# A change to a kernel

A Trainium2 kernel in raw Bass. Each change is traced through the code before it is run; then its result is given, and at the end why.

## The inputs

From the reference program:

~~~python
kernel_name = 'mk_xattn_ffn_d2_seqx_r8_c9b1b0'
~~~

The reference program's inputs, by name, type and shape:

~~~text
x: float32 [4, 512, 128]
ctx_768: float32 [4, 77, 96]
L0_xattn_Wq: float32 [128, 128]
L0_xattn_bq: float32 [128]
L0_xattn_Wk: float32 [96, 128]
L0_xattn_bk: float32 [128]
L0_xattn_Wv: float32 [96, 128]
L0_xattn_bv: float32 [128]
L0_xattn_Wo: float32 [128, 128]
L0_xattn_bo: float32 [128]
L0_ffn_Ws1: float32 [128, 64]
L0_ffn_Ws2: float32 [64, 128]
L0_ffn_W1: float32 [8, 128, 64]
L0_ffn_W2: float32 [8, 64, 128]
L0_ffn_Wr: float32 [128, 8]
L1_xattn_Wq: float32 [128, 128]
L1_xattn_bq: float32 [128]
L1_xattn_Wk: float32 [96, 128]
L1_xattn_bk: float32 [128]
L1_xattn_Wv: float32 [96, 128]
L1_xattn_bv: float32 [128]
L1_ffn_Ws: float32 [128, 8]
L1_ffn_bs: float32 [8]
L1_ffn_W1: float32 [8, 128, 512]
L1_ffn_b1: float32 [8, 512]
L1_ffn_W2: float32 [8, 512, 128]
L1_ffn_b2: float32 [8, 128]
~~~

## The kernel

This version passes the check below. Parts that the changes do not touch are left out, as marked.

~~~python
from contextlib import ExitStack
import numpy as np
import concourse.bass as bass
from concourse import mybir
F32 = mybir.dt.float32
BF16 = mybir.dt.bfloat16
F16 = mybir.dt.float16
I32 = mybir.dt.int32
U16 = mybir.dt.uint16
ALU = mybir.AluOpType
ACT = mybir.ActivationFunctionType
X = mybir.AxisListType.X
P = 128
B, T, D = 4, 512, 128
J = T // P
NT = B * J
NK, DC = 77, 96
H = 16
HD = D // H
HK = H * NK
G = 4
GH = H // G
GK = GH * NK
GC = -(-GK // P)
CW = -(-GK // GC)
CH = G * GC
WINDOW = max(c * CW % NK for c in range(GC)) + CW
GD = GH * HD
E, F = 8, 512
FC = F // P
CAP = B * T // E
SH = CAP // P
F0 = 64
EPS = 1e-5
CLAMP = 1e4
PART_MAX = 256.0
ROW = D + E
BITS = 30
HEAD_GROUPS = ((0, 6), (6, 6), (12, 4))
FAST, SLOTS = 2, CH
def chunk_rows(c):
    return min(CW, GK - c * CW)
def constants():
    r = np.arange(P)
    ident = np.eye(P, dtype=np.float32)
# ... lines 46 to 50 left out
    slot = np.stack([r + P * s for s in range(SH)], 1).astype(np.float32)
    c32 = np.concatenate([ident, head_mask, value_mask, slot], 1)
    prefix = (r[:, None] <= r[None]).astype(np.float32)
    same = r[:, None] // NT == r[None] // NT
    before = (same & (r[:, None] % NT < r[None] % NT)).astype(np.float32)
    ones = np.ones((P, P), np.float32)
    slots = np.broadcast_to(np.arange(CAP, dtype=np.float32), (P, CAP))
    neg = -1.0 * (np.arange(HK)[None] // NK == np.arange(H)[:, None]).astype(np.float32)
    c16 = np.ascontiguousarray(np.concatenate([ident, prefix, before, ones, slots], 1).view(np.uint16)[:, 1::2])
    neg16 = np.ascontiguousarray(neg.view(np.uint16)[:, 1::2])
    tau = r % NT
    tile_row = ((tau // J) * T + tau % J).astype(np.float32)
    own = (r[:, None] // NT == np.arange(E)[None]).astype(np.float32)
    crow = (own * tile_row[:, None]).astype(np.float16)
    step = 1 << FAST
# ... lines 66 to 69 left out
def program(nc, a, out):
    NSTEP = BITS // FAST
    K = (1 << FAST) - 1
    with ExitStack() as ctx:
        def sb(name, shape, dt=F32):
            return ctx.enter_context(nc.sbuf_tensor(name, shape, dt))
        def sem(name):
            return ctx.enter_context(nc.semaphore(name))
        gather_rows = nc.dram_tensor("gather_rows", (B * T, ROW), F32).ap()
        psum = ctx.enter_context(nc.psum_tensor("psum", [P, 8, 512], F32))
        bank = [psum[:, i, :] for i in range(8)]
        NV = GC * GD
        c32 = sb("c32", [P, P + H + NV + SH + E + GH])
        ident = c32[:, 0:P]
        head_mask = c32[:, P:P + H]
        value_mask = c32[:, P + H:P + H + NV].rearrange("p (c d) -> p c d", c=GC)
        slot_no = c32[:, P + H + NV:P + H + NV + SH]
        own = c32[:, P + H + NV + SH:P + H + NV + SH + E]
        part_mask = c32[:, P + H + NV + SH + E:]
        c16 = sb("c16", [P, 4 * P + CAP], BF16)
        neg_head = sb("neg_head", [H, HK], BF16)
        ident16, prefix, before, ones16 = (c16[:, i * P:(i + 1) * P] for i in range(4))
        slots16 = c16[:, 4 * P:4 * P + CAP]
        tile_rows = sb("tile_rows", [P, E], F16)
        bit_steps = sb("bit_steps", [P, NSTEP * K], I32)
        w_kv = sb("w_kv", [DC + 1, 4, D])
        w_q = sb("w_q", [P, 3, D])
        b_q = sb("b_q", [P, 2])
        bo_rows = sb("bo_rows", [P, D])
# ... lines 99 to 143 left out
        r1 = sb("r1", [P, 2, J])
        p1T = sb("p1T", [NK, T])
        xrow = sb("xrow", [P, 2, J, ROW])
        lg = sb("lg", [P, 2, J, E])
        lm = sb("lm", [P, 2, J])
        prob = sb("prob", [P, E, NT])
        zt = sb("zt", [P, 2, K + 1, E])
        cand = sb("cand", [P, K, E])
        ge = sb("ge", [P, K, E, NT], BF16)
        chosen = sb("chosen", [P, E, NT], BF16)
        tot16 = sb("tot16", [P, 1], BF16)
        base = sb("base", [P, 2])
        past = sb("past", [P, CAP], BF16)
        onehot = sb("onehot", [P, CAP], BF16)
        cum = sb("cum", [P, P], BF16)
        cumx = sb("cumx", [P, E, P], BF16)
        le = sb("le", [P, E, P], BF16)
# ... lines 161 to 205 left out
        lg0_ps_done, top0_done, hid_ps_done, hid_done, hid2_done = (sem(n) for n in ("lg0_ps_done", "top0_done", "hid_ps_done", "hid_done", "hid2_done"))
        ffn_ps_done, res2_done = sem("ffn_ps_done"), sem("res2_done")
        q1_ps_done, q1_done, s1_ps_done, sub1_done, exp1_done = (sem(n) for n in ("q1_ps_done", "q1_done", "s1_ps_done", "sub1_done", "exp1_done"))
        p1T_ps_done, p1T_done, o1_ps_done, res3_done, r1_done = (sem(n) for n in ("p1T_ps_done", "p1T_done", "o1_ps_done", "res3_done", "r1_done"))
        lg1_ps_done, sub2_done, exp2_done, prob_done = sem("lg1_ps_done"), sem("sub2_done"), sem("exp2_done"), sem("prob_done")
        ge_done, cnt_ps_done = sem("ge_done"), sem("cnt_ps_done")
        chosen_done, pre_ps_done, tot_done, base_ps_done, cumx_done, idx_ps_done, idx_done = (
            sem(n) for n in ("chosen_done", "pre_ps_done", "tot_done", "base_ps_done", "cumx_done", "idx_ps_done", "idx_done"))
        xinT_ps_done, xinT_done, h_ps_done, gelu_done, y_ps_done, y_done = (
            sem(n) for n in ("xinT_ps_done", "xinT_done", "h_ps_done", "gelu_done", "y_ps_done", "y_done"))
        half_set, settled = sem("half_set"), sem("settled")
        suspect_done, flag_ps_done, flag_done, turn = sem("suspect_done"), sem("flag_ps_done"), sem("flag_done"), sem("turn")
        eq_done, rank_ps_done, ld_g = sem("eq_done"), sem("rank_ps_done"), sem("ld_g")
        dve_chain, pool_chain = sem("dve_chain"), sem("pool_chain")
        def tokens(dram, b):
            return dram[b].rearrange("(p j) d -> p j d", j=J)
        PREFIX = (("fetch", 4), ("rstd0", 2), ("norm0", 1), ("turn0", 1), ("turned0", 1), ("query", 1), ("queried", 1), ("score", 3))
        NAN = PREFIX + (("nan", 6),)
        TILE = PREFIX + (
# ... lines 225 to 234 left out
        LOADS = 32
        NAN_N, TILE_N = sum(n for _, n in NAN), sum(n for _, n in TILE)
        AFTER_NAN = LOADS + NT * NAN_N
        FLAGGED = 5
        TURNS_ALL = AFTER_NAN + FLAGGED + NT * TILE_N
        class Turns:
            def __init__(self, eng, stages, name, at):
                self.eng, self.at, self.k = eng, at + sum(n for _, n in stages[:[m for m, _ in stages].index(name)]), 0
            def __call__(self, held=True):
                self.eng.wait_ge(turn, self.at + self.k)
                if not held and self.eng is nc.vector:
                    self.eng.memset(idle[:, 0:1], 0.0)
                if not held and self.eng is nc.gpsimd:
                    self.eng.tensor_tensor(idle[:, 1:2], half_neg[:, 0:1], half_neg[:, 0:1], ALU.add)
                self.k += 1
            def end(self, ins):
                ins.then_inc(turn, 1)
        arena0, arena1 = (pT[:, u].rearrange("p c t -> p (c t)") for u in range(2))
        spans = {}
# ... lines 254 to 267 left out
        def start_general(eng):
# ... lines 269 to 273 left out
            if eng is nc.sync:
                eng.wait_ge(y_done, E)
                eng.wait_ge(out_add, 16 * SH * E)
                eng.dma_start(g_w1.rearrange("p (e f) -> p e f", e=E), a["L0_ffn_W1"].rearrange("e d f -> d e f")).then_inc(turn, 16)
                eng.dma_start(g_w2, a["L0_ffn_W2"].rearrange("e f d -> f e d")).then_inc(ld_g, 16)
                eng.dma_start(bit_steps[:], a["c_bits"]).then_inc(ld_g, 16)
                eng.wait_ge(ld_g, 32)
                eng.wait_ge(turn, 16)
                for _ in range(16):
                    eng.sem_inc(turn, 1)
# ... lines 284 to 308 left out
        def layer_stats(eng, go):
            go(); go.end(eng.bn_stats(spans["stats"], spans["x"]))
            go(held=False); go.end(eng.bn_aggr(spans["mv"], spans["stats"]))
        def layer_rstd(eng, go):
            go(held=False); go.end(eng.tensor_scalar(spans["ve"], spans["mv"][:, 1:2], EPS, None, ALU.add))
            go(); go.end(eng.tensor_tensor(spans["rstd"], spans["ve"], half_neg[:, 0:1], ALU.pow))
        def normalised(eng, go, to):
            go(); go.end(eng.tensor_scalar(to, spans["x"], spans["mv"][:, 0:1], spans["rstd"], ALU.subtract, ALU.mult))
        def find_nan(eng, i):
            at = LOADS + i * NAN_N
            prefix_stages(eng, NAN, at, i)
            if eng is nc.vector:
                go = Turns(eng, NAN, "nan", at)
                w = spans["w"][:, 0:HK]
                for g, (h0, n) in enumerate(HEAD_GROUPS):
                    go(); go.end(eng.tensor_copy(w[:, h0 * NK:(h0 + n) * NK], bank[2 + g][:, 0:n * NK]))
                go(); go.end(eng.tensor_tensor(w, w, w, ALU.is_equal))
                go(); go.end(eng.tensor_reduce(spans["one"][:, 0:1], w, X, ALU.min))
                go(); go.end(eng.tensor_tensor(finite, finite, spans["one"][:, 0:1], ALU.min))
        def count_nan(eng):
            if eng is nc.vector:
                eng.wait_ge(turn, AFTER_NAN)
                eng.tensor_scalar(suspect16[:], finite, -1.0, 1.0, ALU.mult, ALU.add).then_inc(turn, 1)
                eng.wait_ge(turn, AFTER_NAN + 2)
                eng.tensor_scalar(nan_seen, bank[0][:, 0:1], 0.5, None, ALU.is_gt).then_inc(turn, 1)
                eng.wait_ge(turn, AFTER_NAN + 3)
                eng.tensor_scalar(keep, nan_seen, -1.0, 1.0, ALU.mult, ALU.add).then_inc(turn, 1)
                eng.wait_ge(turn, AFTER_NAN + 4)
                eng.tensor_scalar(uniform, nan_seen, 1.0 / NK, None, ALU.mult).then_inc(turn, 1)
            if eng is nc.tensor:
                eng.wait_ge(turn, AFTER_NAN + 1)
                eng.matmul(bank[0][:, 0:1], ones16, suspect16[:], start=True, stop=True).then_inc(turn, 1)
        def run_tile(eng, i):
            at = AFTER_NAN + FLAGGED + i * TILE_N
            prefix_stages(eng, TILE, at, i)
            def stage(name):
                return Turns(eng, TILE, name, at)
# ... lines 346 to 426 left out
                def turned(name, b, src, rows=P):
                    go = stage(name)
                    go(); go.end(eng.transpose(bank[b][0:rows, 0:P], src, ident))
                def product(name, to, lhsT, rhs):
                    go = stage(name)
                    go(); go.end(eng.matmul(to, lhsT, rhs, start=True, stop=True))
# ... lines 433 to 447 left out
                def one(name, to, src, func=ACT.Copy, **more):
                    go = stage(name)
                    go(); go.end(eng.activation(to, src, func, **more))
# ... lines 451 to 466 left out
            if eng is nc.sync:
                go = stage("store")
                go()
                eng.dma_start(out.rearrange("b (p j) d -> p b j d", j=J)[:, bass.ds(i // J, 1), bass.ds(i % J, 1), :],
                              spans["x"].rearrange("p (a b d) -> p a b d", a=1, b=1)).then_inc(turn, 16)
                eng.dma_start(gather_rows.rearrange("(b p j) n -> p b j n", b=B, j=J)[:, bass.ds(i // J, 1), bass.ds(i % J, 1), :],
                              spans["row"].rearrange("p (a b d) -> p a b d", a=1, b=1)).then_inc(turn, 16)
# ... lines 474 to 496 left out
            def stack_queries(b):
                for r, (part, split) in enumerate(((q_hi, q_hi_done), (q_hi, q_hi_done), (q_lo, q_lo_done), (q_lo, q_lo_done))):
                    if r % 2 == 0:
                        sp.wait_ge(split, b)
                    for g in range(G):
                        sp.dma_start(q_stack[r * GD:(r + 1) * GD, b, g, :],
                                     part[g * GD:(g + 1) * GD, b % 2, :]).then_inc(q_stack_done[b], 16)
# ... lines 504 to 528 left out
        def _(act):
# ... lines 530 to 534 left out
            def copy_T(n, b, ps):
                act.wait_ge(xnT_ps_done[n], b + 1)
                nc.scalar.copy(xnT[:, n, :], ps[:, :]).then_inc(xnT_done[n], 1)
# ... lines 538 to 555 left out
            def q_high(b):
                act.wait_ge(q_ps_done, b)
                if b >= 3:
                    act.wait_ge(q_stack_done[b - 2], 256)
                nc.scalar.activation(q_hi[:, b % 2, :], prep_ps[:, :], ACT.Identity, bias=b_q[:, 0:1]).then_inc(q_hi_done, 1)
            copy_T(0, 1, prep_ps)
            q_high(1)
            for ph in range(B + 3):
                b = ph
                for s in range(SLOTS):
# ... lines 566 to 611 left out
                    if 0 <= t < B and s == 0:
                        act.wait_ge(sub2_done, t + 1)
                        nc.scalar.activation(lg[:, t % 2], lg[:, t % 2], ACT.Exp).then_inc(exp2_done, 1)
            def experts(again):
                for e in range(E):
                    n = again * E + e
                    act.wait_ge(xinT_ps_done, n + 1)
                    nc.scalar.copy(xinT[:, e % 2, :], bank[e % 2][:, 0:CAP]).then_inc(xinT_done, 1)
                    if n >= 2:
                        act.wait_ge(y_ps_done, n - 1)
                    for c in range(FC):
                        act.wait_ge(h_ps_done, n * FC + c + 1)
                        nc.scalar.activation(hg[:, e % 2, c, :], bank[2 + c][:, 0:CAP], ACT.Gelu_apprx_tanh,
                                             bias=b1[:, e * FC + c:e * FC + c + 1]).then_inc(gelu_done, 1)
# ... lines 626 to 635 left out
        def _(pe):
            def transposes(n, b, ps):
                src = xrow[:, b % 2, :, 0:D] if n == 3 else xn[:, n]
                for j in range(J):
                    ins = pe.transpose(ps[:, j * P:(j + 1) * P], src[:, j, :], ident)
                ins.then_inc(xnT_ps_done[n], 1)
            def prep_T(b):
                pe.wait_ge(xn_done[0], b + 1)
                if b == 1:
                    pe.wait_ge(q4_lo_done, 2)
                if b >= 2:
                    pe.wait_ge(mT_done, b - 1)
                if b >= 3:
                    pe.wait_ge(v8_done, b - 2)
                transposes(0, b, prep_ps)
            def prep_q(b):
                pe.wait_ge(xnT_done[0], b + 1)
                pe.matmul(prep_ps[:, :], w_q[:, 0, :], xnT[:, 0, :], start=True, stop=True).then_inc(q_ps_done, 1)
# ... lines 654 to 666 left out
            def maxima_T(b, j):
                pe.wait_ge(max_done, G * (b * J + j + 1))
                if j == 0:
                    if b == 0:
                        pe.wait_ge(q_lo_done, 1)
                    pe.wait_ge(v8_done, b)
                ins = pe.transpose(mT_ps[:, j * P:(j + 1) * P], mrow[:, b % 2, j, :], ident16)
                if j == J - 1:
                    ins.then_inc(mT_ps_done, 1)
            def values(b):
                for c in range(GC):
                    o = c * CW % NK
                    ins = pe.matmul(v_ps[:, c * D:(c + 1) * D], ctxT[:, b, o:o + CW], w_kv[:, 1, :], start=True, stop=True)
                ins.then_inc(v_ps_done, 1)
            def scores_T(b, s):
                if s == 0:
                    pe.wait_ge(mT_done, b + 1)
                if b * CH + s >= 2:
                    pe.wait_ge(exp_done, b * CH + s - 1)
                c, g = s // G, s % G
                n, o = chunk_rows(c), c * CW
                pe.matmul(ST_ps[s % 2][0:n, :], k_stack[:, b, g].rearrange("p h k -> p (h k)")[:, o:o + n], q_stack[:, b, g, :],
                          start=True, stop=False)
                pe.matmul(ST_ps[s % 2][0:n, :], neg_head[:, g * GK + o:g * GK + o + n], mT[:, b % 2, :], start=False,
                          stop=True).then_inc(st_ps_done, 1)
# ... lines 692 to 735 left out
            for ph in range(B + 3):
                b = ph
                for s in range(SLOTS):
# ... lines 739 to 767 left out
                    if b == 0 and s == 9:
                        pe.wait_ge(kT_done, 1)
                        pe.wait_ge(ld_b1, 16)
                        pe.transpose(tail2_ps[:, 0:E * FC], b1_rows[:], ident[0:E * FC, 0:E * FC]).then_inc(b1_ps_done, 1)
                    if 0 <= t < B:
                        if s == 4:
# ... lines 774 to 830 left out
                        if s == 11:
                            pe.wait_ge(xnT_done[3], t + 1)
                            for j in range(J):
                                ins = pe.matmul(logits1[:, j, :], xnT[:, 3, j * P:(j + 1) * P], w_r[:, 1, :], start=True, stop=True)
                            ins.then_inc(lg1_ps_done, 1)
            def threshold(again):
                with pe.Fori(0, NSTEP) as i:
                    pe.wait_ge(ge_done, i + 1 + again * NSTEP)
                    for t in range(NT):
                        ins = pe.matmul(bank[6][:, 0:K * E].rearrange("p (k e) -> p k e", k=K), ones16, ge[:, :, :, t],
                                        start=(t == 0), stop=(t == NT - 1))
                    ins.then_inc(cnt_ps_done, 1)
            def indices(again):
                pe.wait_ge(chosen_done, again + 1)
                pe.matmul(bank[7][:, 0:P], chosen[:].rearrange("p e t -> p (e t)"), prefix, start=True, stop=True).then_inc(pre_ps_done, 1)
                pe.wait_ge(tot_done, again + 1)
                pe.matmul(bank[6][:, 0:1], before, tot16[:], start=True, stop=True).then_inc(base_ps_done, 1)
                pe.wait_ge(cumx_done, again + 1)
                for h in range(SH):
                    oh = onehot[:, h * P:(h + 1) * P]
                    for g in range(2):
                        pe.matmul(bank[2 * h + g][:, :], oh, cumx[:, 4 * g:4 * g + 4, :].rearrange("p e t -> p (e t)"), start=True, stop=True)
                    pe.matmul(bank[4 + h][:, 0:E], oh, tile_rows[:], start=True, stop=True).then_inc(idx_ps_done, 1)
            def experts(again):
                for e in range(E):
                    n = again * E + e
                    pe.wait_ge(got[e], 16 * SH * (again + 1))
                    if e >= 2:
                        pe.wait_ge(xinT_done, n - 1)
                    else:
                        pe.wait_ge(idx_done, again + 1)
                    for h in range(SH):
                        ins = pe.transpose(bank[e % 2][:, h * P:(h + 1) * P], xin[:, e, h, 0:D], ident)
                    ins.then_inc(xinT_ps_done, 1)
                    pe.wait_ge(xinT_done, n + 1)
                    pe.wait_ge(ld_w[e], 32)
                    for c in range(FC):
                        if n >= 1:
                            pe.wait_ge(gelu_done, (n - 1) * FC + c + 1)
                        pe.matmul(bank[2 + c][:, 0:CAP], w1[:, e, c * P:(c + 1) * P], xinT[:, e % 2, :], start=True,
                                  stop=True).then_inc(h_ps_done, 1)
                    if n >= 2:
                        pe.wait_ge(y_done, n - 1)
                    for h in range(SH):
                        for c in range(FC):
                            if h == 0:
                                pe.wait_ge(gelu_done, n * FC + c + 1)
                            ins = pe.matmul(bank[6 + e % 2][:, h * P:(h + 1) * P], hg[:, e % 2, c, h * P:(h + 1) * P], w2[:, e, c, :],
                                            start=(c == 0), stop=(c == FC - 1))
                    ins.then_inc(y_ps_done, 1)
# ... lines 881 to 883 left out
            pe.wait_ge(suspect_done, 1)
            pe.matmul(bank[7][0:1, 0:1], ones16[:, 0:1], suspect16[:], start=True, stop=True).then_inc(flag_ps_done, 1)
            pe.wait_ge(flag_done, 1)
            experts(0)
            with pe.If(pe.value_load(flag[0:1, 0:1], min_val=0, max_val=1) > 0):
                with pe.Fori(0, NT) as i:
                    find_nan(pe, i)
                count_nan(pe)
                with pe.Fori(0, NT) as i:
                    run_tile(pe, i)
                threshold(1)
                pe.wait_ge(eq_done, 1)
                pe.matmul(bank[6][:, 0:E * B], prefix, eqb[:], start=True, stop=True)
                pe.matmul(bank[7][:, 0:E * B], ones16, eqb[:], start=True, stop=True)
                pe.matmul(bank[7][:, E * B:E * B + E], ones16, gtb[:], start=True, stop=True).then_inc(rank_ps_done, 1)
                indices(1)
                experts(1)
        @block.vector
        def _(dve):
            count = [0]
            def settle(ins):
                count[0] += 1
                ins.then_inc(dve_chain, 1)
                dve.wait_ge(dve_chain, count[0])
            def ln_stats(n, src):
                for j in range(J):
                    ins = dve.bn_stats(stats[:, n, j, :], src[:, j, :])
                settle(ins)
                for j in range(J):
                    ins = dve.bn_aggr(mv[:, n, j, :], stats[:, n, j, :])
                ins.then_inc(var_done[n], 1)
            def ln_apply(n, b, src, dst):
                dve.wait_ge(rstd_done[n], b + 1)
                for j in range(J):
                    ins = dve.tensor_scalar(dst[:, j, :], src[:, j, :], mv[:, n, j, 0:1], rstd[:, n, j:j + 1],
                                            ALU.subtract, ALU.mult)
                ins.then_inc(xn_done[n], 1)
            def rtiles(b):
                return res[:, b * J:(b + 1) * J, :]
            def ln0(b):
                src = x[:, b * J:(b + 1) * J, :]
                dve.wait_ge(ld_x[b], 16)
                ln_stats(0, src)
                if b >= 1:
                    dve.wait_ge(xnT_ps_done[0], b)
                ln_apply(0, b, src, xn[:, 0])
            def q_low(b):
                dve.wait_ge(q_hi_done, b)
                if b >= 3:
                    dve.wait_ge(q_stack_done[b - 2], 256)
                dve.scalar_tensor_tensor(q_lo[:, b % 2, :], prep_ps[:, :], b_q[:, 0:1], q_hi[:, b % 2, :], ALU.add,
                                         ALU.subtract).then_inc(q_lo_done, 1)
            def maxima(b, j):
                for g in range(G):
                    u = (b * J + j) * G + g
                    dve.wait_ge(s_ps_done, u + 1)
                    dve.tensor_reduce(mrow[:, b % 2, j, g * GH:(g + 1) * GH], S_ps[u % 2][:, 0:GK].rearrange("p (h k) -> p h k", h=GH),
                                      X, ALU.max).then_inc(max_done, 1)
            def maxima_out(b):
                dve.wait_ge(mT_ps_done, b + 1)
                dve.tensor_copy(mT[:, b % 2, :], mT_ps).then_inc(mT_done, 1)
                dve.tensor_reduce(reach[:, b:b + 1], mrow[:, b % 2].rearrange("p j h -> p (j h)"), X, ALU.max,
                                  apply_absolute_value=True)
            def values_out(b):
                dve.wait_ge(v_ps_done, b + 1)
                for c in range(GC):
                    ins = dve.tensor_tensor(v8[0:CW, b, c], v_ps[:, c * D:(c + 1) * D].rearrange("p (g d) -> p g d", g=G),
                                            value_mask[0:CW, c, :].unsqueeze(1).broadcast_to([CW, G, GD]), ALU.mult)
                ins.then_inc(v8_done, 1)
            def normalise(b):
                dve.wait_ge(o_ps_done, b + 1)
                settle(dve.reciprocal(rden[:], den_ps[:, :]))
                dve.tensor_tensor(attT[:], O_ps[:, :], rden[:], ALU.mult).then_inc(attT_done, 1)
            with nc.allow_low_precision("a shift of the exponent that numerator and denominator share"):
# ... lines 958 to 974 left out
                dve.tensor_tensor(k_stack[:, 0], k_parts[:, :, 0, :].unsqueeze(2).broadcast_to([P, G, GH, NK]),
                                  part_mask.unsqueeze(1).unsqueeze(3).broadcast_to([P, G, GH, NK]), ALU.mult).then_inc(k_stack_done, 1)
                for u in range(2):
                    dve.wait_ge(q4_hi_done, u + 1)
# ... lines 979 to 1065 left out
                            settle(dve.tensor_reduce(lm[:, t % 2, :], l, X, ALU.add))
                            settle(dve.reciprocal(lm[:, t % 2, :], lm[:, t % 2, :]))
                            settle(dve.tensor_tensor(xrow[:, t % 2, :, D:ROW], l, lm[:, t % 2].unsqueeze(2).broadcast_to([P, J, E]), ALU.mult))
                            dve.tensor_copy(prob[:, :, t * J:(t + 1) * J].rearrange("p e j -> p j e"),
                                            xrow[:, t % 2, :, D:ROW]).then_inc(prob_done, 1)
                def threshold(again):
                    settle(dve.memset(zt[:, 0, :, :], 0.0))
                    z = zt[:, 0]
                    steps_before = count[0]
                    with dve.Fori(0, NSTEP) as i:
                        n = steps_before + 3 * i
                        dve.tensor_tensor(cand[:].bitcast(I32), z[:, 0, :].bitcast(I32).unsqueeze(1).broadcast_to([P, K, E]),
                                          bit_steps[:, 0:K].unsqueeze(2).broadcast_to([P, K, E]), ALU.bitwise_or).then_inc(dve_chain, 1)
                        dve.wait_ge(dve_chain, n + 1)
                        dve.tensor_tensor(ge[:], prob[:].unsqueeze(1).broadcast_to([P, K, E, NT]),
                                          cand[:].unsqueeze(3).broadcast_to([P, K, E, NT]), ALU.is_ge).then_inc(ge_done, 1)
                        dve.tensor_scalar(bit_steps[:, 0:K], bit_steps[:, 0:K], FAST, None, ALU.logical_shift_right)
                        dve.wait_ge(cnt_ps_done, i + 1 + again * NSTEP)
                        dve.scalar_tensor_tensor(z[:, 1:K + 1, :], bank[6][:, 0:K * E].rearrange("p (k e) -> p k e", k=K),
                                                 CAP - 0.5, cand[:], ALU.is_ge, ALU.mult).then_inc(dve_chain, 1)
                        dve.wait_ge(dve_chain, n + 2)
                        dve.tensor_reduce(zt[:, 1, 0, :], z.rearrange("p k e -> p e k"), X, ALU.max).then_inc(dve_chain, 1)
                        dve.wait_ge(dve_chain, n + 3)
                        dve.tensor_copy(z[:, 0, :], zt[:, 1, 0, :]).then_inc(settled, 1)
                        dve.wait_ge(settled, i + 1 + again * NSTEP)
                    count[0] += 3 * NSTEP
                thr = zt[:, 0, 0, :]
                def indices(again):
                    dve.wait_ge(pre_ps_done, again + 1)
                    dve.tensor_copy(tot16[:], bank[7][:, P - 1:P]).then_inc(tot_done, 1)
                    dve.wait_ge(base_ps_done, again + 1)
                    settle(dve.tensor_copy(base[:, 0:1], bank[6][:, 0:1]))
                    dve.tensor_scalar(cum[:], bank[7][:, 0:P], base[:, 0:1], None, ALU.add)
                    settle(dve.tensor_tensor(base[:, 1:2], bank[7][:, P - 1:P], base[:, 0:1], ALU.add))
                    for e in range(E):
                        dve.tensor_scalar(cumx[:, e, :], cum[:], own[:, e:e + 1], None, ALU.mult)
                    settle(dve.tensor_scalar(past[:], slots16, base[:, 1:2], None, ALU.is_ge))
                    dve.scalar_tensor_tensor(onehot[:], slots16, base[:, 0:1], past[:], ALU.is_ge, ALU.subtract).then_inc(cumx_done, 1)
                    for h in range(SH):
                        dve.wait_ge(idx_ps_done, again * SH + h + 1)
                        for g in range(2):
                            ins = dve.tensor_scalar(le[:, 4 * g:4 * g + 4, :], bank[2 * h + g][:, :].rearrange("p (e t) -> p e t", e=4),
                                                    slot_no[:, h:h + 1], None, ALU.is_le)
                        settle(ins)
                        settle(dve.tensor_reduce(pcount[:, h, :], le[:], X, ALU.add))
                        ins = dve.scalar_tensor_tensor(idx[:, h, :], pcount[:, h, :], float(J), bank[4 + h][:, 0:E],
                                                       ALU.mult, ALU.add)
                    ins.then_inc(idx_done, 1)
                def experts(again):
                    for e in range(E):
                        dve.wait_ge(y_ps_done, again * E + e + 1)
                        settle(dve.tensor_tensor(y[:, e], bank[6 + e % 2][:, 0:CAP].rearrange("p (h d) -> p h d", h=SH),
                                                 b2_rows[:, e, :].unsqueeze(1).broadcast_to([P, SH, D]), ALU.add))
                        dve.tensor_tensor(y[:, e], y[:, e], xin[:, e, :, D + e].unsqueeze(2).broadcast_to([P, SH, D]),
                                          ALU.mult).then_inc(y_done, 1)
                dve.wait_ge(ld_rc, 32)
                dve.wait_ge(prob_done, B)
                threshold(0)
                dve.tensor_tensor(chosen[:], prob[:], thr.unsqueeze(2).broadcast_to([P, E, NT]), ALU.is_ge).then_inc(chosen_done, 1)
                indices(0)
                settle(dve.tensor_reduce(suspect[:, 0:1], reach[:], X, ALU.max))
                settle(dve.tensor_scalar(suspect[:, 0:1], suspect[:, 0:1], 0.98 * CLAMP, None, ALU.is_gt))
                def any_false(ok, column):
                    settle(dve.tensor_reduce(suspect[:, column:column + 1], ok, X, ALU.min))
                    settle(dve.tensor_scalar(suspect[:, column:column + 1], suspect[:, column:column + 1], -1.0, 1.0, ALU.mult, ALU.add))
# ... lines 1131 to 1144 left out
                settle(dve.tensor_scalar(suspect[:, 4:5], base[:, 1:2], CAP + 0.5, None, ALU.is_gt))
                dve.tensor_reduce(suspect16[:], suspect[:, 0:5], X, ALU.max).then_inc(suspect_done, 1)
                dve.wait_ge(flag_ps_done, 1)
                dve.tensor_scalar(flag[:], bank[7][0:1, 0:1], 0.5, None, ALU.is_gt).then_inc(flag_done, 1)
                dve.wait_ge(ld_b2, 16)
                experts(0)
                dve.wait_ge(flag_done, 1)
                with dve.If(dve.value_load(flag[0:1, 0:1], min_val=0, max_val=1) > 0):
# ... lines 1153 to 1157 left out
                    with dve.Fori(0, NT) as i:
                        run_tile(dve, i)
                    dve.wait_ge(turn, TURNS_ALL)
                    threshold(1)
                    eq = ge[:, 0]
                    gt = ge[:, 1]
                    settle(dve.tensor_tensor(eq, prob[:], thr.unsqueeze(2).broadcast_to([P, E, NT]), ALU.is_equal))
                    settle(dve.tensor_tensor(gt, prob[:], thr.unsqueeze(2).broadcast_to([P, E, NT]), ALU.is_gt))
                    settle(dve.tensor_reduce(eqb[:].rearrange("p (e b) -> p e b", e=E), eq.rearrange("p e (b j) -> p e b j", b=B), X, ALU.add))
                    dve.tensor_reduce(gtb[:], gt, X, ALU.add).then_inc(eq_done, 1)
                    dve.wait_ge(rank_ps_done, 1)
                    settle(dve.tensor_scalar(need[:], bank[7][:, E * B:E * B + E], -1.0, float(CAP), ALU.mult, ALU.add))
                    eb = eqb[:].rearrange("p (e b) -> p e b", e=E)
                    total = bank[7][:, 0:E * B].rearrange("p (e b) -> p e b", e=E)
# ... lines 1172 to 1176 left out
                    for j in range(1, J):
                        settle(dve.tensor_tensor(rk[:, :, :, j], rk[:, :, :, j - 1],
                                                 eq.rearrange("p e (b j) -> p e b j", b=B)[:, :, :, j - 1], ALU.add))
                    settle(dve.tensor_tensor(rank[:], rank[:], need[:].unsqueeze(2).broadcast_to([P, E, NT]), ALU.is_lt))
                    settle(dve.tensor_tensor(rank[:], rank[:], eq, ALU.mult))
                    dve.tensor_tensor(chosen[:], rank[:], gt, ALU.add).then_inc(chosen_done, 1)
                    indices(1)
                    experts(1)
        @block.gpsimd
        def _(pool):
            count = [0]
            def settle(ins):
                count[0] += 1
                ins.then_inc(pool_chain, 1)
                pool.wait_ge(pool_chain, count[0])
            def ln_rstd(n, b):
                pool.wait_ge(var_done[n], b + 1)
                settle(nc.gpsimd.tensor_scalar(ve[:, n, :], mv[:, n, :, 1], EPS, None, ALU.add))
                nc.gpsimd.tensor_tensor(rstd[:, n, :], ve[:, n, :], half_neg[:], ALU.pow).then_inc(rstd_done[n], 1)
            def stack_keys(b):
                nc.gpsimd.tensor_tensor(k_stack[:, b], k_parts[:, :, b, :].unsqueeze(2).broadcast_to([P, G, GH, NK]),
                                        part_mask.unsqueeze(1).unsqueeze(3).broadcast_to([P, G, GH, NK]), ALU.mult).then_inc(k_stack_done, 1)
            def residual(b):
                nc.gpsimd.tensor_tensor(res[:, b * J:(b + 1) * J, :], x[:, b * J:(b + 1) * J, :],
                                        bo_rows[:].unsqueeze(1).broadcast_to([P, J, D]), ALU.add).then_inc(res0_done, 1)
            pool.wait_ge(ld_k, 32)
            nc.gpsimd.tensor_copy(w_k4[:], w_kv[:, 0, :].rearrange("p (g d) -> p g d", g=G).unsqueeze(2).broadcast_to([DC + 1, G, 4, GD])
# ... lines 1204 to 1239 left out
            flat = out.rearrange("b t d -> (b t) d")
            def experts(again):
                pool.wait_ge(idx_done, again + 1)
                for e in range(E):
                    for h in range(SH):
                        nc.gpsimd.indirect_dma_start(xin[:, e, h, :], None, gather_rows, bass.IndirectOffsetOnAxis(idx[:, h, e:e + 1], 0),
                                                     bounds_check=B * T - 1, oob_is_err=False).then_inc(got[e], 16)
                for e in range(E):
                    n = again * E + e
                    pool.wait_ge(y_done, n + 1)
                    if n >= 1:
                        pool.wait_ge(out_add, 16 * SH * n)
                    for h in range(SH):
                        nc.gpsimd.indirect_dma_start(flat, bass.IndirectOffsetOnAxis(idx[:, h, e:e + 1], 0), y[:, e, h, :], None,
                                                     bounds_check=B * T - 1, oob_is_err=True, compute_op=ALU.add).then_inc(out_add, 16)
                pool.wait_ge(out_add, 16 * SH * E * (again + 1))
            for b in range(B):
                pool.wait_ge(rows_out[b], 16)
# ... lines 1258 to 1268 left out
_INS = ["x", "ctx_768", "L0_xattn_Wq", "L0_xattn_bq", "L0_xattn_Wk", "L0_xattn_bk", "L0_xattn_Wv", "L0_xattn_bv",
# ... lines 1270 to 1272 left out
def kernel(**inputs):
    import concourse.bacc as bacc
    from concourse.bass_utils import run_bass_kernel_spmd
    nc = bacc.Bacc("TRN2", target_bir_lowering=False, num_devices=1)
    arrays, args = {}, {}
    for name, v in [(n, np.ascontiguousarray(inputs[n])) for n in _INS] + list(constants().items()):
        arrays[f"in_{name}"] = v
        args[name] = nc.dram_tensor(f"in_{name}", v.shape, mybir.dt.from_np(v.dtype), kind="ExternalInput").ap()
    out = nc.dram_tensor("out_0", (B, T, D), F32, kind="ExternalOutput").ap()
    program(nc, args, out)
    r = run_bass_kernel_spmd(nc, [arrays], core_ids=[0])
    return r.results[0]["out_0"]
~~~

## The check

Each version is built for the chip and then run in the instruction-level simulator with its race detector on. The run must end, and the outputs must be finite and agree with the reference within bounds. A version can fail by a data race, a semaphore race, a deadlock, NaN or inf, wrong values, a read of memory that it has not written, or a refusal by the build. The simulator fills memory that was never written with NaN and refuses most reads of bytes that still belong to an earlier tile.

## Change 1, to the kernel above

~~~diff
--- before.py
+++ after.py
@@ -54,9 +54,10 @@
     same = r[:, None] // NT == r[None] // NT
     before = (same & (r[:, None] % NT < r[None] % NT)).astype(np.float32)
     ones = np.ones((P, P), np.float32)
+    same = same.astype(np.float32)
     slots = np.broadcast_to(np.arange(CAP, dtype=np.float32), (P, CAP))
     neg = -1.0 * (np.arange(HK)[None] // NK == np.arange(H)[:, None]).astype(np.float32)
-    c16 = np.ascontiguousarray(np.concatenate([ident, prefix, before, ones, slots], 1).view(np.uint16)[:, 1::2])
+    c16 = np.ascontiguousarray(np.concatenate([ident, prefix, before, ones, same, slots], 1).view(np.uint16)[:, 1::2])
     neg16 = np.ascontiguousarray(neg.view(np.uint16)[:, 1::2])
     tau = r % NT
     tile_row = ((tau // J) * T + tau % J).astype(np.float32)
@@ -86,10 +87,10 @@
         slot_no = c32[:, P + H + NV:P + H + NV + SH]
         own = c32[:, P + H + NV + SH:P + H + NV + SH + E]
         part_mask = c32[:, P + H + NV + SH + E:]
-        c16 = sb("c16", [P, 4 * P + CAP], BF16)
+        c16 = sb("c16", [P, 5 * P + CAP], BF16)
         neg_head = sb("neg_head", [H, HK], BF16)
-        ident16, prefix, before, ones16 = (c16[:, i * P:(i + 1) * P] for i in range(4))
-        slots16 = c16[:, 4 * P:4 * P + CAP]
+        ident16, prefix, before, ones16, same16 = (c16[:, i * P:(i + 1) * P] for i in range(5))
+        slots16 = c16[:, 5 * P:5 * P + CAP]
         tile_rows = sb("tile_rows", [P, E], F16)
         bit_steps = sb("bit_steps", [P, NSTEP * K], I32)
         w_kv = sb("w_kv", [DC + 1, 4, D])
@@ -147,11 +148,15 @@
         lg = sb("lg", [P, 2, J, E])
         lm = sb("lm", [P, 2, J])
         prob = sb("prob", [P, E, NT])
-        zt = sb("zt", [P, 2, K + 1, E])
-        cand = sb("cand", [P, K, E])
-        ge = sb("ge", [P, K, E, NT], BF16)
+        probT = sb("probT", [P, P])
+        thr = sb("thr", [P, K + 1])
+        cand = sb("cand", [P, K])
+        ge = sb("ge", [P, 2, E, NT], BF16)
         chosen = sb("chosen", [P, E, NT], BF16)
-        tot16 = sb("tot16", [P, 1], BF16)
+        chosenT = sb("chosenT", [P, P], BF16)
+        passing = sb("passing", [P, P], BF16)
+        count16 = sb("count16", [P, K], BF16)
+        pre = sb("pre", [P, P], BF16)
         base = sb("base", [P, 2])
         past = sb("past", [P, CAP], BF16)
         onehot = sb("onehot", [P, CAP], BF16)
@@ -209,8 +214,9 @@
         p1T_ps_done, p1T_done, o1_ps_done, res3_done, r1_done = (sem(n) for n in ("p1T_ps_done", "p1T_done", "o1_ps_done", "res3_done", "r1_done"))
         lg1_ps_done, sub2_done, exp2_done, prob_done = sem("lg1_ps_done"), sem("sub2_done"), sem("exp2_done"), sem("prob_done")
         ge_done, cnt_ps_done = sem("ge_done"), sem("cnt_ps_done")
-        chosen_done, pre_ps_done, tot_done, base_ps_done, cumx_done, idx_ps_done, idx_done = (
-            sem(n) for n in ("chosen_done", "pre_ps_done", "tot_done", "base_ps_done", "cumx_done", "idx_ps_done", "idx_done"))
+        probT_ps_done, part_ps_done, chosenT_done = sem("probT_ps_done"), sem("part_ps_done"), sem("chosenT_done")
+        chosen_done, chosenT_ps_done, pre_done, base_ps_done, cumx_done, idx_ps_done, idx_done = (
+            sem(n) for n in ("chosen_done", "chosenT_ps_done", "pre_done", "base_ps_done", "cumx_done", "idx_ps_done", "idx_done"))
         xinT_ps_done, xinT_done, h_ps_done, gelu_done, y_ps_done, y_done = (
             sem(n) for n in ("xinT_ps_done", "xinT_done", "h_ps_done", "gelu_done", "y_ps_done", "y_done"))
         half_set, settled = sem("half_set"), sem("settled")
@@ -834,17 +840,13 @@
                                 ins = pe.matmul(logits1[:, j, :], xnT[:, 3, j * P:(j + 1) * P], w_r[:, 1, :], start=True, stop=True)
                             ins.then_inc(lg1_ps_done, 1)
             def threshold(again):
+                pe.transpose(bank[7][:, 0:P], prob[:].rearrange("p e t -> p (e t)"), ident).then_inc(probT_ps_done, 1)
                 with pe.Fori(0, NSTEP) as i:
                     pe.wait_ge(ge_done, i + 1 + again * NSTEP)
-                    for t in range(NT):
-                        ins = pe.matmul(bank[6][:, 0:K * E].rearrange("p (k e) -> p k e", k=K), ones16, ge[:, :, :, t],
-                                        start=(t == 0), stop=(t == NT - 1))
-                    ins.then_inc(cnt_ps_done, 1)
+                    pe.matmul(bank[6][:, 0:K], same16, count16[:], start=True, stop=True).then_inc(cnt_ps_done, 1)
             def indices(again):
-                pe.wait_ge(chosen_done, again + 1)
-                pe.matmul(bank[7][:, 0:P], chosen[:].rearrange("p e t -> p (e t)"), prefix, start=True, stop=True).then_inc(pre_ps_done, 1)
-                pe.wait_ge(tot_done, again + 1)
-                pe.matmul(bank[6][:, 0:1], before, tot16[:], start=True, stop=True).then_inc(base_ps_done, 1)
+                pe.wait_ge(pre_done, again + 1)
+                pe.matmul(bank[6][:, 0:1], before, pre[:, P - 1:P], start=True, stop=True).then_inc(base_ps_done, 1)
                 pe.wait_ge(cumx_done, again + 1)
                 for h in range(SH):
                     oh = onehot[:, h * P:(h + 1) * P]
@@ -892,10 +894,15 @@
                 with pe.Fori(0, NT) as i:
                     run_tile(pe, i)
                 threshold(1)
+                pe.wait_ge(chosenT_done, 1)
+                pe.transpose(bank[6][:, 0:P // 2].bitcast(BF16), chosenT[:], ident16)
+                pe.transpose(bank[7][:, 0:P // 2].bitcast(BF16), passing[:], ident16).then_inc(part_ps_done, 1)
                 pe.wait_ge(eq_done, 1)
                 pe.matmul(bank[6][:, 0:E * B], prefix, eqb[:], start=True, stop=True)
                 pe.matmul(bank[7][:, 0:E * B], ones16, eqb[:], start=True, stop=True)
                 pe.matmul(bank[7][:, E * B:E * B + E], ones16, gtb[:], start=True, stop=True).then_inc(rank_ps_done, 1)
+                pe.wait_ge(chosen_done, 1)
+                pe.transpose(bank[6][:, 0:P // 2].bitcast(BF16), chosen[:].rearrange("p e t -> p (e t)"), ident16).then_inc(chosenT_ps_done, 1)
                 indices(1)
                 experts(1)
         @block.vector
@@ -1069,34 +1076,32 @@
                             dve.tensor_copy(prob[:, :, t * J:(t + 1) * J].rearrange("p e j -> p j e"),
                                             xrow[:, t % 2, :, D:ROW]).then_inc(prob_done, 1)
                 def threshold(again):
-                    settle(dve.memset(zt[:, 0, :, :], 0.0))
-                    z = zt[:, 0]
+                    dve.memset(thr[:], 0.0)
+                    dve.wait_ge(probT_ps_done, again + 1)
+                    settle(dve.tensor_copy(probT[:], bank[7][:, 0:P]))
                     steps_before = count[0]
                     with dve.Fori(0, NSTEP) as i:
                         n = steps_before + 3 * i
-                        dve.tensor_tensor(cand[:].bitcast(I32), z[:, 0, :].bitcast(I32).unsqueeze(1).broadcast_to([P, K, E]),
-                                          bit_steps[:, 0:K].unsqueeze(2).broadcast_to([P, K, E]), ALU.bitwise_or).then_inc(dve_chain, 1)
+                        dve.tensor_tensor(cand[:].bitcast(I32), thr[:, 0:1].bitcast(I32).broadcast_to([P, K]), bit_steps[:, 0:K],
+                                          ALU.bitwise_or).then_inc(dve_chain, 1)
                         dve.wait_ge(dve_chain, n + 1)
-                        dve.tensor_tensor(ge[:], prob[:].unsqueeze(1).broadcast_to([P, K, E, NT]),
-                                          cand[:].unsqueeze(3).broadcast_to([P, K, E, NT]), ALU.is_ge).then_inc(ge_done, 1)
+                        for k in range(K):
+                            ins = dve.tensor_scalar(passing[:], probT[:], cand[:, k:k + 1], None, ALU.is_ge, ALU.add,
+                                                    accum_out=count16[:, k:k + 1])
+                        ins.then_inc(ge_done, 1)
                         dve.tensor_scalar(bit_steps[:, 0:K], bit_steps[:, 0:K], FAST, None, ALU.logical_shift_right)
                         dve.wait_ge(cnt_ps_done, i + 1 + again * NSTEP)
-                        dve.scalar_tensor_tensor(z[:, 1:K + 1, :], bank[6][:, 0:K * E].rearrange("p (k e) -> p k e", k=K),
-                                                 CAP - 0.5, cand[:], ALU.is_ge, ALU.mult).then_inc(dve_chain, 1)
+                        dve.scalar_tensor_tensor(thr[:, 1:K + 1], bank[6][:, 0:K], CAP - 0.5, cand[:], ALU.is_ge, ALU.mult).then_inc(dve_chain, 1)
                         dve.wait_ge(dve_chain, n + 2)
-                        dve.tensor_reduce(zt[:, 1, 0, :], z.rearrange("p k e -> p e k"), X, ALU.max).then_inc(dve_chain, 1)
+                        dve.tensor_reduce(thr[:, 0:1], thr[:], X, ALU.max).then_inc(dve_chain, 1)
                         dve.wait_ge(dve_chain, n + 3)
-                        dve.tensor_copy(z[:, 0, :], zt[:, 1, 0, :]).then_inc(settled, 1)
-                        dve.wait_ge(settled, i + 1 + again * NSTEP)
                     count[0] += 3 * NSTEP
-                thr = zt[:, 0, 0, :]
                 def indices(again):
-                    dve.wait_ge(pre_ps_done, again + 1)
-                    dve.tensor_copy(tot16[:], bank[7][:, P - 1:P]).then_inc(tot_done, 1)
+                    dve.tensor_tensor_scan(pre[:], ones16, chosenT[:], 0.0, ALU.mult, ALU.add).then_inc(pre_done, 1)
                     dve.wait_ge(base_ps_done, again + 1)
                     settle(dve.tensor_copy(base[:, 0:1], bank[6][:, 0:1]))
-                    dve.tensor_scalar(cum[:], bank[7][:, 0:P], base[:, 0:1], None, ALU.add)
-                    settle(dve.tensor_tensor(base[:, 1:2], bank[7][:, P - 1:P], base[:, 0:1], ALU.add))
+                    dve.tensor_scalar(cum[:], pre[:], base[:, 0:1], None, ALU.add)
+                    settle(dve.tensor_tensor(base[:, 1:2], pre[:, P - 1:P], base[:, 0:1], ALU.add))
                     for e in range(E):
                         dve.tensor_scalar(cumx[:, e, :], cum[:], own[:, e:e + 1], None, ALU.mult)
                     settle(dve.tensor_scalar(past[:], slots16, base[:, 1:2], None, ALU.is_ge))
@@ -1121,7 +1126,7 @@
                 dve.wait_ge(ld_rc, 32)
                 dve.wait_ge(prob_done, B)
                 threshold(0)
-                dve.tensor_tensor(chosen[:], prob[:], thr.unsqueeze(2).broadcast_to([P, E, NT]), ALU.is_ge).then_inc(chosen_done, 1)
+                settle(dve.tensor_scalar(chosenT[:], probT[:], thr[:, 0:1], None, ALU.is_ge))
                 indices(0)
                 settle(dve.tensor_reduce(suspect[:, 0:1], reach[:], X, ALU.max))
                 settle(dve.tensor_scalar(suspect[:, 0:1], suspect[:, 0:1], 0.98 * CLAMP, None, ALU.is_gt))
@@ -1161,8 +1166,11 @@
                     threshold(1)
                     eq = ge[:, 0]
                     gt = ge[:, 1]
-                    settle(dve.tensor_tensor(eq, prob[:], thr.unsqueeze(2).broadcast_to([P, E, NT]), ALU.is_equal))
-                    settle(dve.tensor_tensor(gt, prob[:], thr.unsqueeze(2).broadcast_to([P, E, NT]), ALU.is_gt))
+                    settle(dve.tensor_scalar(chosenT[:], probT[:], thr[:, 0:1], None, ALU.is_equal))
+                    dve.tensor_scalar(passing[:], probT[:], thr[:, 0:1], None, ALU.is_gt).then_inc(chosenT_done, 1)
+                    dve.wait_ge(part_ps_done, 1)
+                    settle(dve.tensor_copy(eq.rearrange("p e t -> p (e t)"), bank[6][:, 0:P // 2].bitcast(BF16)))
+                    settle(dve.tensor_copy(gt.rearrange("p e t -> p (e t)"), bank[7][:, 0:P // 2].bitcast(BF16)))
                     settle(dve.tensor_reduce(eqb[:].rearrange("p (e b) -> p e b", e=E), eq.rearrange("p e (b j) -> p e b j", b=B), X, ALU.add))
                     dve.tensor_reduce(gtb[:], gt, X, ALU.add).then_inc(eq_done, 1)
                     dve.wait_ge(rank_ps_done, 1)
@@ -1180,6 +1188,8 @@
                     settle(dve.tensor_tensor(rank[:], rank[:], need[:].unsqueeze(2).broadcast_to([P, E, NT]), ALU.is_lt))
                     settle(dve.tensor_tensor(rank[:], rank[:], eq, ALU.mult))
                     dve.tensor_tensor(chosen[:], rank[:], gt, ALU.add).then_inc(chosen_done, 1)
+                    dve.wait_ge(chosenT_ps_done, 1)
+                    settle(dve.tensor_copy(chosenT[:], bank[6][:, 0:P // 2].bitcast(BF16)))
                     indices(1)
                     experts(1)
         @block.gpsimd
~~~

### Trace

1. The diff, hunk by hunk.
- constants: `same` becomes a float32 [128,128] block and enters `c16` before `slots`.
- c16 tile: it widens from 4P+CAP to 5P+CAP columns; `same16` is added and `slots16` moves to 5P.
- SBUF: `zt` and `tot16` go. `probT`, `thr`, `chosenT`, `passing`, `count16` and `pre` come. `cand` becomes [P,3], `ge` [P,2,E,NT].
- Semaphores: `probT_ps_done`, `part_ps_done`, `chosenT_done`, `chosenT_ps_done` and `pre_done` come; `pre_ps_done` and `tot_done` go.
- PE `threshold`: an f32 transpose of `prob` into bank 7, then one matmul per step into bank 6. PE `indices`: one matmul fewer, and the `chosen_done` wait is gone.
- PE flagged branch: two bf16 transposes into banks 6 and 7, later one of `chosen` into bank 6.
- DVE: `threshold`, `indices`, the selection and the flagged branch are rewritten on the transposed layout.

2. Constants. `before` uses the boolean `same` before it is cast, so the order is right. The concatenation has 5*128+CAP columns with CAP = 4*512/8 = 256, which matches `sb("c16", [P, 5 * P + CAP], BF16)`. The load line is left out. Ones are exact in the upper 16 bits. Closed.

3. Arithmetic of a search step. `prob` has columns e*16+t, so `probT` row q = e*16+t holds 128 tokens. `count16[q,k]` is at most 128, exact in bf16. `same16` sums the 16 rows of one expert, giving its count on all 16 partitions. NSTEP is 15 and K is 3. `thr[:, 1:4]` takes passing candidates, and the max over `thr[:]` includes the old value. The values match the former search.

4. DVE chain in the loop. Increments of `dve_chain` per trip: `cand`, the `scalar_tensor_tensor` and the reduce, three in all. Trip 0 waits for n+1, n+2, n+3; trip 7 has n = steps_before+21; trip 14 has +42, ending at +45. `count[0] += 3 * NSTEP` adds 45. The removed `settled` copy leaves nothing uncovered, since the reduce writes `thr[:, 0:1]` and the n+3 wait follows. Does the reduce's own output damage its input? The single result per partition comes after all four inputs. The initial memset of `thr` precedes the settled copy on a strict FIFO. Count agrees.

5. `passing` is written three times per trip with no reader in the loop; the Vector queue is FIFO, as the Trainium skill's page on TensorE states. `ge_done` rides on the third instruction, after the accumulators of the first two. The bf16 accumulator sits inside `with nc.allow_low_precision(`. PE reads `count16` after `ge_done`, and DVE overwrites it only after `cnt_ps_done`. Bank 6 is read by DVE before the next `ge_done`. These pairs are ordered.

6. The new PE line: `pe.transpose(bank[7][:, 0:P], prob[:].rearrange("p e t -> p (e t)"), ident).then_inc(probT_ps_done, 1)`. It is the first line of `threshold`, ahead of any wait. Formerly PE never read `prob`; its first instruction there stood behind `ge_done`, which DVE gave only after `dve.wait_ge(prob_done, B)`. What now orders this read after DVE's write `dve.tensor_copy(prob[:, :, t * J:(t + 1) * J]...).then_inc(prob_done, 1)`? Inside `threshold`, nothing does. DVE's `dve.wait_ge(probT_ps_done, again + 1)` runs the other way: DVE waits for PE.

7. First call, again = 0. The last printed PE work of the main loop is `logits1` for t = 3, which increments `lg1_ps_done`. After it DVE subtracts, ScalarE waits `sub2_done` and runs Exp, then DVE reduces, takes a reciprocal, scales and copies to `prob[:, :, 12:16]`. PE has no part in those steps. If PE goes straight on to `threshold(0)`, the transpose meets unwritten columns 12..15 of each expert while DVE is still to write them. The lines 881 to 883, which hold the call, are left out, and a wait on `prob_done` there cannot be excluded from print.

8. Second call, again = 1, whose call site is printed: `with pe.Fori(0, NT) as i:` / `run_tile(pe, i)` / `threshold(1)`. DVE has `dve.wait_ge(turn, TURNS_ALL)` before its `threshold(1)`; PE has no such line. Formerly PE waited `ge_done` at 16, which follows DVE's turn wait. Now PE transposes directly after its last stage of tile 15. Parts of `run_tile` are left out, so the stage that writes `prob` for tile 15 is not printed; but a probability comes after PE's router product, so PE's last `go()` would not cover it unless a later PE stage exists. The branch runs only when the flag is set. The same protection is missing here too.

9. Bank 7 at the new early transpose: on the first call the selection's former first write to bank 7 stood behind `chosen_done`. Now the bank is written before any DVE handshake, so an earlier ScalarE or VectorE reader of it is also unordered unless left-out lines wait. The names of the banks used by the tail are left out.

10. Rest of the selection. `chosenT` is settled before `indices(0)`. The scan state is 1*state+`chosenT`, giving the cumulative count formerly made with `prefix`. PE reads `pre[:, P - 1:P]` after `pre_done` at 1 and then 2. DVE reads `pre` after `base_ps_done`, which follows `pre_done`. `chosen_done` is now incremented once, and PE waits it for 1 in the flagged branch. Consistent.

11. Flagged branch. The two bf16 transposes follow `chosenT_done`; the outputs are 64 fp32 columns viewed as 128 bf16, of even length and unit step, so each element lands at its own address. TensorE finishes in order, so `part_ps_done` on the second covers the first. DVE copies `eq` and `gt`, both settled, before `eq_done` lets PE reuse banks 6 and 7. The last transpose waits `chosen_done`, after the settled bank reads. Ordered. SBUF grows by roughly 1 KiB per partition; the total cannot be formed.

12. Weighing. The arithmetic, shapes and the DVE chain hold. The fault that stands is the transpose of `prob` by PE without a wait in `threshold`: at the first call it is met before anything else unless a left-out line waits for `prob_done`, and at the second call no printed line orders it. The forecast is a data race between DVE's write of `prob` and PE's read, ahead of any wrong value it may cause. The uncertainty lies in the three left-out lines and in whether the flagged branch is taken.

Verdict before the run: it fails with a data race (chance of passing: 29 in 100).

### Result

The version failed with a data race.

~~~text
RaceCondition: Single-core race (core 0)
WRITE(passing) without proper synchronization with prior op WRITE(passing) which is DVE instruction #402, but this WRITE is only synchronized with DVE instructions through #401.
Prior Instruction I-2863 : DVE TensorScalarPtr wait:S[dve_chain]>=R[DVE_tmp_2860] out=[dt.bfloat16@passing_set:[[128, 128], [1, 128]], dt.bfloat16@count16_set:[[3, 128], [1, 1]]] in=[dt.float32@probT_set:[[128, 128], [1, 128]], dt.float32@cand_set:[[3, 128], [1, 1]]] op0=AluOpType.is_ge reverse0=False op1=AluOpType.add reverse1=False apply_transpose=False is_tensor_scalar_addr=False is_scalar_tensor_tensor=False is_tensor_tensor_scan=False negate_second_output=False 
Current Instruction I-2864 : DVE TensorScalarPtr out=[dt.bfloat16@passing_set:[[128, 128], [1, 128]], dt.bfloat16@count16_set+1:[[3, 128], [1, 1]]] in=[dt.float32@probT_set:[[128, 128], [1, 128]], dt.float32@cand_set+1:[[3, 128], [1, 1]]] op0=AluOpType.is_ge reverse0=False op1=AluOpType.add reverse1=False apply_transpose=False is_tensor_scalar_addr=False is_scalar_tensor_tensor=False is_tensor_tensor_scan=False negate_second_output=False 
~~~

## Trying a fix

Two Vector writes of `passing` collide: I-2863, DVE #402, fills `count16` column 0, and I-2864 fills column 1. I-2864 is synchronised only through #401. The change's `for k in range(K)` sends three `tensor_scalar` outputs to one `passing[:]`; only the last increments `ge_done`, and nothing waits between them. Step 5 took queue order for completion. A repair must wait for each write before the next. Chaining them on `dve_chain` does so without more SBUF: `cand`, two comparisons, the `scalar_tensor_tensor` and the reduce make K + 2 = 5 increments a trip. Separate outputs would also do, but the space total is unknown. Step 8's missing wait is mended too: before `threshold(1)` PE gets the `TURNS_ALL` wait that DVE has.

~~~diff
--- before.py
+++ after.py
@@ -894,4 +894,5 @@
                 with pe.Fori(0, NT) as i:
                     run_tile(pe, i)
+                pe.wait_ge(turn, TURNS_ALL)
                 threshold(1)
                 pe.wait_ge(chosenT_done, 1)
@@ -1082,19 +1083,19 @@
                     steps_before = count[0]
                     with dve.Fori(0, NSTEP) as i:
-                        n = steps_before + 3 * i
+                        n = steps_before + (K + 2) * i
                         dve.tensor_tensor(cand[:].bitcast(I32), thr[:, 0:1].bitcast(I32).broadcast_to([P, K]), bit_steps[:, 0:K],
                                           ALU.bitwise_or).then_inc(dve_chain, 1)
-                        dve.wait_ge(dve_chain, n + 1)
                         for k in range(K):
+                            dve.wait_ge(dve_chain, n + 1 + k)
                             ins = dve.tensor_scalar(passing[:], probT[:], cand[:, k:k + 1], None, ALU.is_ge, ALU.add,
                                                     accum_out=count16[:, k:k + 1])
-                        ins.then_inc(ge_done, 1)
+                            ins.then_inc(dve_chain if k < K - 1 else ge_done, 1)
                         dve.tensor_scalar(bit_steps[:, 0:K], bit_steps[:, 0:K], FAST, None, ALU.logical_shift_right)
                         dve.wait_ge(cnt_ps_done, i + 1 + again * NSTEP)
                         dve.scalar_tensor_tensor(thr[:, 1:K + 1], bank[6][:, 0:K], CAP - 0.5, cand[:], ALU.is_ge, ALU.mult).then_inc(dve_chain, 1)
-                        dve.wait_ge(dve_chain, n + 2)
+                        dve.wait_ge(dve_chain, n + K + 1)
                         dve.tensor_reduce(thr[:, 0:1], thr[:], X, ALU.max).then_inc(dve_chain, 1)
-                        dve.wait_ge(dve_chain, n + 3)
-                    count[0] += 3 * NSTEP
+                        dve.wait_ge(dve_chain, n + K + 2)
+                    count[0] += (K + 2) * NSTEP
                 def indices(again):
                     dve.tensor_tensor_scan(pre[:], ones16, chosenT[:], 0.0, ALU.mult, ALU.add).then_inc(pre_done, 1)
~~~

Waits n + 1 to n + 3 now precede the three comparisons, n + 4 the reduce and n + 5 the next trip; fifteen trips add 75, as `count[0]` does. The third `passing` write is covered by the n + 4 wait before the next trip. PE's added wait repeats a total that DVE already reaches. The run passed the first `prob` transpose, so a wait likely stands in the omitted lines. Later new code, the scan and flagged branch, has not yet run and may hide another fault. Chance of passing: 80 in 100.

The patched version passed the check.

The run confirms the chained patch; nothing was run on a chip. For the check it cures the fault. "A repair must wait for each write before the next" is false: as the same cause says, separate outputs would also do. The added `TURNS_ALL` wait was not tested alone, and whether the flagged branch ran in the check is not printed. The forecast's "likely stands in the omitted lines" is a guess.

## Why change 1 failed

The deciding rule is the message's: a second write of the same bytes on the Vector engine needs a wait that covers the first or an explicit drain between them, and queue order does not suffice. The Trainium skill's VectorE page likewise denies that the pipeline flush is a data-visibility fence, though it measured read-after-write. Before the change each trip wrote `ge[:]` once. These `passing` values are dead: the flagged branch rewrites them before PE reads, so only the checker objects.

On a chip. Only the checker objects to this; by the code and the pages no harm to the result on a chip follows (not run).

The trace in hindsight. The trace reached the outcome by a wrong cause. Step 5 held the fault and closed it: "`passing` is written three times per trip with no reader in the loop; the Vector queue is FIFO". Step 12 sums up that "the DVE chain hold": the counts of step 4 do, but in the failing version no `dve_chain` increment stands between those writes.

Steps 6, 7 and 12 blamed PE's transpose of `prob` on the first call, resting on left-out lines. The run got past DVE's wait on `probT_ps_done` and stopped later, and the patched version passes with no wait added there, so left-out lines likely order it. Step 8's gap on the second call is closed in the patched version by `pe.wait_ge(turn, TURNS_ALL)`; whether it would have raced was not run. Step 9 was also open on left-out lines.

To carry over. When an instruction kept for its accumulator output is repeated in a loop, check its discarded main output too: for the checker, back-to-back writes of one scratch buffer on the Vector engine need a wait or an explicit drain between them, or separate slices.
